# A change to a kernel

A Trainium2 kernel in raw Bass. Each change is traced through the code before it is run; then its result is given, and at the end why.

## The inputs

The reference program's inputs, by name, type and shape:

~~~text
L0_attn_x: float32 [1, 2048, 256]
L0_attn_W_qkv: float32 [2048, 256]
L0_attn_W_z: float32 [1024, 256]
L0_attn_W_b: float32 [16, 256]
L0_attn_W_a: float32 [16, 256]
L0_attn_W_out: float32 [256, 1024]
L0_attn_conv_w: float32 [2048, 1, 4]
L0_attn_dt_bias: float32 [16]
L0_attn_A_log: float32 [16]
L0_attn_norm_weight: float32 [64]
L0_ffn_norm_w: float32 [256]
L0_ffn_router_w: float32 [32, 256]
L0_ffn_w1: float32 [32, 256, 256]
L0_ffn_w2: float32 [32, 128, 256]
L0_ffn_sg: float32 [256, 256]
L0_ffn_su: float32 [256, 256]
L0_ffn_sd: float32 [256, 256]
~~~

## The kernel

This version passes the check below. Parts that the changes do not touch are left out, as marked.

~~~python
from contextlib import ExitStack
import concourse.bass as bass
from concourse import mybir
F32 = mybir.dt.float32
I32 = mybir.dt.int32
U32 = mybir.dt.uint32
ACT = mybir.ActivationFunctionType
ALU = mybir.AluOpType
X = mybir.AxisListType.X
P = 128
T, DIM = 2048, 256
KD = DIM // P
NB = T // P
NP = NB // 2
NK, NV, DH = 8, 16, 64
C = 64
KT = NK // 2
H = C // 2
TAPS = 4
QKV = 2 * NK * DH + NV * DH
ZD = NV * DH
UT = ZD // P
W2 = 2 * P
WX = W2 + TAPS - 1
RP = min(P, NB * NV)
RG = NB * NV // RP
E, I, TOPK = 32, 128, 4
EV = E + 2
UNIT = KD * 2 * I + DIM
STRIDE = T + P
WIDE = DIM + 2
TILES = TOPK * T // P + E - 1
SLOTS = 8
LN_EPS, EPS = 1e-5, 1e-6
MAGIC = 0x5F3759DF
POOL_STEPS = 22
EL = 5 + 2 * (H - 1)
ITEMS = [("shared", b) for b in range(NB)] + [("tile", j) for j in range(TILES)]
def weave(*threads):
    spots = [((k + 0.5) / len(t), n, k, item) for n, t in enumerate(threads) for k, item in enumerate(t)]
    return [s[3] for s in sorted(spots, key=lambda s: s[:3])]
def tiles_of(first, count):
    out = []
    for gg in range(first, first + count):
        out += [("proj", 2 * gg), ("mul", 2 * gg)]
        if gg > first:
            out += [("tap", gg - 1), ("silu", gg - 1)]
        out += [("proj", 2 * gg + 1), ("mul", 2 * gg + 1)]
    gg = first + count - 1
    return out + [("tap", gg), ("silu", gg)]
def chain_of(b):
    out = []
    for n in (2 * b, 2 * b + 1):
        out += [("ks", n), ("sd", n)]
        if n + 1 < 2 * NB:
            out += [("kqs", n + 1), ("ebload", n + 2)]
        out += [("r", n), ("u", n), ("ue", n), ("up", n), ("ku", n), ("su", n), ("au", n), ("oe", n)]
    return out
def tail_of(b):
    return [("osq", b), ("z", b, 0), ("nin", b), ("zs", b, 0), ("npow", b), ("z", b, 1), ("zs", b, 1), ("yn", b), ("yt", b, 0),
            ("yg", b, 0), ("yt", b, 1), ("yg", b, 1), ("op", b), ("x2", b), ("lnp", b), ("xin", b + 1), ("xn", b), ("rmp", b),
            ("hh", b), ("ht", b), ("rt", b), ("mx", b), ("ex", b), ("base", b), ("tk", b), ("rank", b), ("slot", b), ("send", b),
            ("blank", b + 2)]
def schedule():
    out = [("xload", 0), ("dload", 0), ("dload", 1), ("ebload", 0)]
    for p in range(NP + 2):
        q = p - 1
        built = 0 <= q < NP
        first = []
        if built:
            solve = [("nl", q)] + [("el", q, j) for j in range(H - 1)]
            first = weave(solve, tiles_of(8 * q + 4, 4) + [("vt", 2 * q), ("vx", 2 * q)])
            first += [("xt", q), ("pm", q), ("pe", q), ("tm", q), ("tc", q)]
            if q == 0:
                first += [("kqs", 0), ("ebload", 1)]
        chain, end = 2 * p - 3, 2 * p - 4
        out += weave(*(t for t in (first, chain_of(chain) if 0 <= chain < NB else [],
                                   tail_of(end) if 0 <= end < NB else []) if t))
        second = []
        if p < NP:
            second = [("xload", p + 1)] if p + 1 < NP else []
            second += tiles_of(8 * p, 4) + [("ss", p), ("kt", p, 0), ("ssq", p), ("rpow", p), ("kt", p, 1)]
            second += [("kn", p, 0), ("kn", p, 1), ("kb", p, 0), ("ke", p, 0), ("kb", p, 1), ("ke", p, 1)]
            for s in range(2):
                second += [("scan", 2 * p + s), ("kk", p, s), ("nt", p, s)]
            second += [("dload", 2 * p + 2), ("dload", 2 * p + 3), ("lx", p)]
        if built:
            second += [("vt", 2 * q + 1), ("vx", 2 * q + 1)]
        chain, end = 2 * p - 2, 2 * p - 3
        closing = tail_of(end) if 0 <= end < NB else []
        if p == NP + 1:
            closing = []
            step = 0
            for item in tail_of(end):
                closing.append(item)
                if item[0] in ("x2", "xn", "rt", "ex", "tk", "rank", "slot", "send") and step < NB - 3:
                    closing.append(("experts", step))
                    step += 1
            closing += [("lists", 0), ("experts", step), ("rows", 0), ("experts", step + 1), ("table", 0)]
            closing += [("experts", n) for n in range(step + 2, len(ITEMS) + 2)]
        out += weave(*(t for t in (second, chain_of(chain) if 0 <= chain < NB else [], closing) if t))
        if p == NP:
            out += [("early", 0)]
        if p == NP + 1:
            pass
    return out
SCHEDULE = schedule()
class Chain:
    def __init__(self, engine, sem):
        self.engine, self.sem, self.count = engine, sem, 0
    def done(self, instruction):
        self.count += 1
        instruction.then_inc(self.sem, 1)
        self.engine.wait_ge(self.sem, self.count)
def wait(engine, sem, value):
    if value > 0:
        engine.wait_ge(sem, value)
def gated_delta_moe(nc, x, w_qkv, w_z, w_ab, w_out, conv_w, dt_bias, a_log, head_w, ffn_w, w_router, w12, out):
    ctx = ExitStack()
    with ctx:
        def sem(name):
            return ctx.enter_context(nc.semaphore(name))
        def sb(name, *dims, dt=F32):
            t = ctx.enter_context(nc.sbuf_tensor(name, [P] + list(dims), dt))
            return t[(slice(None),) * (len(dims) + 1)]
        def region(name, size):
            whole, used = sb(name, size), [0]
            def carve(*dims):
                n = 1
                for d in dims:
                    n *= d
                a = whole[:, used[0]:used[0] + n]
                used[0] += n
                assert used[0] <= size, (name, used[0])
                names = "abcde"[:len(dims)]
                return a.rearrange(f"p ({' '.join(names)}) -> p {' '.join(names)}", **dict(zip(names, dims))) if len(dims) > 1 else a
            def rewind(at=0):
                used[0] = at
            def here():
                return used[0]
            return whole, carve, rewind, here
        base = nc.dram_tensor("base", (T, DIM), F32).ap()
        slotted = nc.dram_tensor("slotted", (E * STRIDE + P, WIDE), F32).ap()
        picked = nc.dram_tensor("picked", (TOPK * T, DIM), F32).ap()
        xtd = nc.dram_tensor("xtd", (KD, P, T + TAPS - 1), F32).ap()
        htd = nc.dram_tensor("htd", (KD, P, T), F32).ap()
        tab = nc.dram_tensor("tab", (4, NB * NV, P), F32).ap()
# ... lines 148 to 151 left out
        lx = carve(C, 2 * NV)
        nl = carve(H, H)
        tl = carve(H, H)
        tmp = carve(256)
# ... lines 156 to 161 left out
        at = carve(4, NV, C)
# ... lines 163 to 185 left out
        xt2 = hold(3, KD, WX)
# ... lines 187 to 213 left out
        before_me = sb("before_me", P)
        ones = sb("ones", P)
        parind = sb("parind", 2)
        kbm = sb("kbm", 2)
        notfirst = sb("notfirst", 1)
        zero3 = sb("zero3", TAPS - 1)
        mhalf = sb("mhalf", 16)
        beta, nbeta, dec = sb("beta", NB, NV), sb("nbeta", NB, NV), sb("dec", NB, NV)
        ec = sb("ec", NB, 2, KT, 2)
        bl = sb("bl", 2, NP, H)
        cw = sb("cw", QKV // P, TAPS)
        fw = sb("fw", DIM)
        wr = sb("wr", KD, E)
        hw = sb("hw", 1)
        rin = sb("rin", 32)
        rn = sb("rn", 4, 32)
        nrm = sb("nrm", 4, NV)
        small = sb("small", 24, 16)
        xin = sb("xin", DIM)
# ... lines 233 to 243 left out
        blank = sb("blank", WIDE)
# ... lines 245 to 248 left out
        ps = [ctx.enter_context(nc.psum_tensor(f"ps{n}", [P, 512], F32)) for n in range(8)]
        banks = [t[:, :] for t in ps]
        W = banks[0:3]
        W3, OA, OB, UA, UB = banks[3:8]
        O, U = (OA, OB), (UA, UB)
        s_in, s_w, s_pool, s_vch = (sem(n) for n in ("inputs_loaded", "weights_loaded", "pool_steps", "vector_steps"))
        s_xt = [sem(f"xt_loaded_{k}") for k in range(3)]
# ... lines 256 to 258 left out
        s_y = [sem(f"tile_rows_sent_{k}") for k in range(SLOTS)]
        s_f = [sem(f"picked_in_{k}") for k in range(4)]
        s_o = [sem(f"out_stored_{k}") for k in range(2)]
        s_acc = [sem(f"base_in_{k}") for k in range(2)]
        s_hts = [sem(f"hts_in_{k}") for k in range(2)]
        S = {n: sem(n) for n in (
            "consts", "xc_out", "xsq_out", "xn_out", "xt_t", "xt_out", "xt_stored", "ab_mm", "beta_tanh", "sp_in", "sp_exp", "sp_ln",
            "alog_exp", "gate_out", "sum_mm", "sum_exp", "tab_in", "tab_t", "tab_out", "tab_stored", "bl_in", "wo_out",
            "proj_mm", "mul_out", "tap", "silu_out", "sqr_out", "ss_mm", "ssq_out", "rn_out", "kt_mm", "kn_out", "kb_mm", "ke_out",
            "scan_out", "kk_mm", "at_out", "lx_out", "el", "xt_turned", "pm_mm", "pe_out", "tm_mm", "te_out", "vt_mm", "vx_out",
            "eb_in", "kqs_out", "ks_mm", "sd_out", "r_out", "u_mm", "ue_out", "up_out", "ku_mm", "s_out", "au_mm", "o_out",
            "osq_out", "nin_out", "npow_out", "yn_out", "z_mm", "zs_out", "yt_mm", "yg_out", "op_mm", "x_in", "x2_out", "ln_in",
            "ln_pow", "rms_in", "rms_pow", "h_out", "base_out", "base_stored", "h_t", "htb_in", "ht_stored", "rt_mm", "rt_in", "rt_exp",
            "hot_out", "rank_mm", "rank_in", "slot_out", "sent", "blank_sent", "rows_out", "rows_t", "table_out",
            "x_t", "ht_in", "up_mm", "silu_done", "act_out", "act_t", "act_in", "down_mm", "y_done", "fin_out")}
        def half(e):
            return slice(C * e, C * e + C)
        def bank_of(g):
            return W[(g % 8 + (0 if g % 16 >= 8 else 2)) % 3]
        def heads(ap, hp):
            return ap.rearrange("p (kt hp r) d -> p kt hp r d", kt=KT, hp=2)[:, :, hp, :, :]
        block = ctx.enter_context(nc.Block())
        @block.sync
        def _(sp):
# ... lines 283 to 288 left out
            by_rank = slotted[0:E * STRIDE, :].rearrange("(e r) w -> r e w", e=E)
            def blank_ranks(t):
                sp.wait_ge(S["blank_sent"], 16 * (t + 1))
                sp.dma_start(by_rank[t * P:(t + 1) * P, :, :],
                             blank.unsqueeze(1).broadcast_to([P, E, WIDE])).then_inc(S["blank_sent"], 16)
            sp.wait_ge(S["consts"], 2)
            sp.dma_start(slotted[E * STRIDE:E * STRIDE + P, :], blank).then_inc(S["blank_sent"], 16)
            sp.wait_ge(S["xt_out"], NB // 2)
            for k in range(KD):
                sp.dma_start(xtd[k, :, 0:TAPS - 1], zero3).then_inc(S["xt_stored"], 16)
                sp.dma_start(xtd[k, :, TAPS - 1:T + TAPS - 1], xts[:, k, :]).then_inc(S["xt_stored"], 16)
            sp.wait_ge(S["tab_out"], 4)
            sp.dma_start(tab.rearrange("q (g p) t -> p q g t", p=RP), rows8[0:RP, :, :, :]).then_inc(S["tab_stored"], 16)
            sp.wait_ge(S["tab_stored"], 16)
            for e in range(2):
                for kb in range(2):
                    at_ = C * e + H * kb
                    sp.dma_start(bl[at_:at_ + H, kb, :, :],
                                 tab[3, :, at_:at_ + H].rearrange("(p m) t -> m p t", p=NP)).then_inc(S["bl_in"], 16)
            sp.wait_ge(S["xt_stored"], 16 * 2 * KD)
            def stage(name, *ix):
                if name == "xload":
                    p, = ix
                    wait(sp, S["z_mm"], 4 * (p - 3) + 4)
                    wait(sp, S["proj_mm"], 16 * (p - 3) + 16)
                    sp.dma_start(xt2[:, p % 3, :, :], xtd[:, :, W2 * p:W2 * p + WX].rearrange("k p t -> p k t")).then_inc(s_xt[p % 3], 16)
                if name == "dload" and ix[0] < NB:
                    b, = ix
                    wait(sp, S["at_out"], 2 * (b - 2) + 2)
                    for e in range(2):
                        src = tab[0, b * NV:(b + 1) * NV, half(e)].unsqueeze(0).broadcast_to([C, NV, C])
                        sp.dma_start(decay[half(e), b % 2, :, :], src).then_inc(s_d[b % 2], 16)
                if name == "ebload" and ix[0] < 2 * NB:
                    n, = ix
                    b, e = n // 2, n % 2
                    wait(sp, S["kqs_out"], 2 * n)
                    for kind in range(2):
                        rows = tab[1 + kind, b * NV:(b + 1) * NV, half(e)].rearrange("(kt hp r) t -> hp kt r t", kt=KT, hp=2)
                        for hp in range(2):
                            for r in range(2):
                                sp.dma_start(eb[half(hp), kind, :, r, :],
                                             rows[hp, :, r, :].unsqueeze(0).broadcast_to([C, KT, C])).then_inc(S["eb_in"], 16)
                if name == "xin" and ix[0] < NB:
                    b, = ix
                    sp.wait_ge(S["x2_out"], b)
                    sp.dma_start(xin, x[b * P:(b + 1) * P, :]).then_inc(S["x_in"], 16)
                if name == "base":
                    b, = ix
                    sp.wait_ge(S["base_out"], b + 1)
                    sp.dma_start(base[b * P:(b + 1) * P, :], row[:, 2, :]).then_inc(S["base_stored"], 16)
                    sp.wait_ge(S["htb_in"], b + 1)
                    sp.dma_start(htd[:, :, b * P:(b + 1) * P].rearrange("k p t -> p k t"), htb).then_inc(S["ht_stored"], 16)
                    if b == NB - 1:
                        load_results(1, b, b + 1)
                if name == "blank" and ix[0] <= NB:
                    blank_ranks(ix[0])
                if name == "early":
                    sp.wait_ge(S["te_out"], 2 * NP)
                    sp.wait_ge(S["vt_mm"], 2 * NB)
                    sp.wait_ge(S["at_out"], 2 * NB)
                    load_experts(0)
                if name == "oe" and ix[0] == 2 * NB - 1:
                    sp.wait_ge(S["au_mm"], 2 * NB)
                    sp.wait_ge(S["s_out"], 2 * NB)
                    load_experts(1)
                    load_results(0, 0, NB - 1)
            def load_experts(k):
                lo, hi = parts[k][0] * UNIT, parts[k][1] * UNIT
                sp.dma_start(arena[:, lo:hi], w12[:, lo:hi]).then_inc(s_ew[k], 16)
            def load_results(k, lo, hi):
                sp.wait_ge(S["base_stored"], 16 * hi)
                sp.wait_ge(S["ht_stored"], 16 * hi)
                sp.dma_start(hts[:, :, lo * P:hi * P], htd[:, :, lo * P:hi * P].rearrange("k p t -> p k t")).then_inc(s_hts[k], 16)
                sp.dma_start(acc[:, lo:hi, :], base[lo * P:hi * P, :].rearrange("(b p) d -> p b d", p=P)).then_inc(s_acc[k], 16)
            blank_ranks(0)
            blank_ranks(1)
            for item in SCHEDULE:
                stage(*item)
            sp.wait_ge(S["table_out"], 1)
            sp.wait_ge(S["sent"], 16 * TOPK * NB)
            sp.wait_ge(S["blank_sent"], 16 * (NB + 2))
            for j in range(TILES):
                at_ = sp.value_load(table[0:1, 0, j:j + 1], min_val=0, max_val=E * STRIDE)
                wait(sp, s_y[j % SLOTS], 16 * (j // SLOTS))
                sp.dma_start(xrow[:, j % SLOTS, :], slotted[bass.ds(at_, P), :]).then_inc(s_x[j % SLOTS], 16)
            sp.wait_ge(S["down_mm"], len(ITEMS))
            for k in range(SLOTS):
                sp.wait_ge(s_y[k], 16 * ((TILES - 1 - k) // SLOTS + 1))
            rows = picked.rearrange("(b p k) d -> b p k d", k=TOPK, b=NB)
            for b in range(NB):
                wait(sp, S["fin_out"], b - 3)
                sp.dma_start(fin4[:, b % 4, :, :], rows[b]).then_inc(s_f[b % 4], 16)
            for k in range(2):
                sp.wait_ge(s_o[k], 16 * (NB // 2))
        def eliminate(engine, e, p, j):
            rows, cols = H - 1 - j, j + 1
            step = EL * p + 5 + 2 * j
            t = tmp[:, 0:rows * cols].rearrange("p (i k) -> p i k", i=rows)
            engine.wait_ge(S["el"], step)
            e.tensor_tensor(t, nl[:, j + 1:H, j:j + 1].broadcast_to([P, rows, cols]),
                            tl[:, j:j + 1, 0:cols].broadcast_to([P, rows, cols]), ALU.mult).then_inc(S["el"], 1)
            engine.wait_ge(S["el"], step + 1)
            e.tensor_tensor(tl[:, j + 1:H, 0:cols], tl[:, j + 1:H, 0:cols], t, ALU.add).then_inc(S["el"], 1)
        @block.gpsimd
        def _(pool):
            g = nc.gpsimd
            steps = [0]
            def build(ins):
                steps[0] += 1
                ins.then_inc(s_pool, 1)
                pool.wait_ge(s_pool, steps[0])
            def keep(ap, pattern, base_, mult, op=ALU.is_ge, fill=0.0):
                build(g.affine_select(out=ap, in_=ap, pattern=pattern, compare_op=op, fill=fill, base=base_, channel_multiplier=mult))
# ... lines 402 to 416 left out
            build(g.memset(parind, 1.0))
            keep(parind, [[-DH, 2]], 0, 1)
            keep(parind, [[DH, 2]], DH - 1, -1)
            build(g.memset(kbm, 0.0))
            for q in range(4):
                build(g.memset(kbm[H * q:H * q + H, q % 2:q % 2 + 1], 1.0))
            build(g.memset(delta, 0.0))
            for e in range(2):
                keep(delta.rearrange("p (h i) -> p h i", h=NV), [[0, NV], [-1, C]], -C * e, 1, ALU.not_equal, 1.0)
            build(g.memset(bl, 0.0))
            build(g.memset(mhalf, -0.5))
            build(g.memset(state, 0.0))
            build(g.iota(iota, pattern=[[1, E]], base=0, channel_multiplier=0, allow_small_or_imprecise_dtypes=True))
            build(g.memset(ones, 1.0))
            build(g.memset(before_me, 1.0))
            keep(before_me, [[1, P]], -1, -1)
            build(g.iota(expert_at, pattern=[[STRIDE, E]], base=0, channel_multiplier=0, allow_small_or_imprecise_dtypes=True))
            build(g.iota(lane[:, 0:1], pattern=[[1, 1]], base=0, channel_multiplier=1, allow_small_or_imprecise_dtypes=True))
            build(g.iota(dest, pattern=[[1, TOPK]], base=-P * TOPK, channel_multiplier=TOPK, allow_small_or_imprecise_dtypes=True))
            build(g.memset(cnt[:, 0, :], 0.0))
            build(g.memset(blank, 0.0))
            g.memset(blank[:, DIM + 1:DIM + 2], 1.0).then_inc(S["consts"], 1)
            def power(out_, in_, name):
                g.tensor_tensor(out_, in_, mhalf[:, 0:in_.shape[1]], ALU.pow).then_inc(S[name], 1)
            def stage(name, *ix):
                if name == "rpow":
                    p, = ix
                    pool.wait_ge(S["ssq_out"], p + 1)
                    wait(pool, S["yn_out"], 2 * (p - 3))
                    for k in range(2):
                        power(rn[:, p % 4, 16 * k:16 * k + 16], rin[:, 16 * k:16 * k + 16], "rn_out")
                if name == "nl":
                    p, = ix
                    pool.wait_ge(S["bl_in"], 64)
                    pool.wait_ge(S["lx_out"], p + 1)
                    wait(pool, S["tm_mm"], p)
                    wait(pool, S["xt_turned"], 2 * p)
                    at_ = EL * p
                    def scaled(k):
                        return bl[:, k, p, :].unsqueeze(2).broadcast_to([P, H, H])
                    g.tensor_tensor(nl, lx[:, 0:H, :], scaled(0), ALU.mult).then_inc(S["el"], 1)
                    g.tensor_tensor(tl, lx[:, H:C, :], scaled(1), ALU.mult).then_inc(S["el"], 1)
                    pool.wait_ge(S["el"], at_ + 2)
                    g.tensor_tensor(nl, nl, tl, ALU.add).then_inc(S["el"], 1)
                    pool.wait_ge(S["el"], at_ + 3)
                    flat = tl.rearrange("p a b -> p (a b)")
                    g.memset(flat, 0.0).then_inc(S["el"], 1)
                    pool.wait_ge(S["el"], at_ + 4)
                    g.memset(flat[:, 0:H * H:H + 1], 1.0).then_inc(S["el"], 1)
                if name == "el" and ix[1] < POOL_STEPS:
                    eliminate(pool, g, *ix)
                if name == "kqs":
                    n, = ix
                    b, e, p = n // 2, n % 2, n // 4
                    lo = C * (n % 4)
                    pool.wait_ge(S["eb_in"], 128 * (n + 1))
                    pool.wait_ge(S["ke_out"], b + 1)
                    wait(pool, S["ks_mm"], n - 1)
                    for kind in range(2):
                        to = C * (kind if e == 0 else 1 - kind)
# ... lines 477 to 479 left out
                if name == "sd":
                    n, = ix
                    pool.wait_ge(S["ks_mm"], n + 1)
                    wait(pool, S["s_out"], n)
                    pool.wait_ge(S["sum_exp"], 7)
                    g.tensor_tensor(state, state, ec[:, n // 2, n % 2, :, :].unsqueeze(3).broadcast_to([P, KT, 2, DH]),
                                    ALU.mult).then_inc(S["sd_out"], 1)
                if name == "npow":
                    b, = ix
                    pool.wait_ge(S["nin_out"], b + 1)
                    power(nrm[:, 1, :], nrm[:, 0, :], "npow_out")
                if name == "lnp":
                    b, = ix
                    pool.wait_ge(S["ln_in"], b + 1)
                    power(small[:, 18, 0:1], small[:, 19, 0:1], "ln_pow")
                if name == "rmp":
                    b, = ix
                    pool.wait_ge(S["rms_in"], b + 1)
                    power(small[:, 20, 0:1], small[:, 21, 0:1], "rms_pow")
                if name == "send":
                    b, = ix
                    pool.wait_ge(S["slot_out"], b + 1)
                    pool.wait_ge(S["blank_sent"], 16 * (b + 2))
                    for k in range(TOPK):
                        g.indirect_dma_start(out=slotted, out_offset=bass.IndirectOffsetOnAxis(ap=slots[:, k:k + 1], axis=0),
# ... lines 505 to 507 left out
            def experts(n):
                if n < 2 or ITEMS[n - 2][0] != "tile":
                    return
                j = ITEMS[n - 2][1]
                pool.wait_ge(S["y_done"], n - 1)
                to = xrow[:, j % SLOTS, DIM + 1:DIM + 2].bitcast(U32)
                g.indirect_dma_start(out=picked, out_offset=bass.IndirectOffsetOnAxis(ap=to, axis=0), in_=yrow[:, j % SLOTS, :],
                                     in_offset=None, bounds_check=TOPK * T - 1, oob_is_err=False).then_inc(s_y[j % SLOTS], 16)
# ... lines 516 to 518 left out
        def _(act):
# ... lines 520 to 548 left out
            def stage(name, *ix):
# ... lines 550 to 555 left out
                if name == "silu":
# ... lines 557 to 559 left out
                    if jj < 4:
                        wait(act, S["kqs_out"], 8 * (p - 1))
                        wait(act, S["kk_mm"], 2 * (p - 1))
                        dst = kqn[:, p % 2, 1 - jj // 2, 2 * (jj % 2):2 * (jj % 2) + 2, :]
                    else:
                        wait(act, S["vt_mm"], 4 * p)
                        dst = vraw[:, 2 * (jj - 4):2 * (jj - 3), :]
                    a.activation(dst, ca[:, gg % 2, :, :], ACT.Silu).then_inc(S["silu_out"], 1)
                    if jj < 4:
                        act.wait_ge(S["silu_out"], gg + 1)
                        wait(act, S["pm_mm"], p)
                        wait(act, S["lx_out"], p)
                        a.activation(sq[:, 2 * jj:2 * jj + 2, :], dst, ACT.Square).then_inc(S["sqr_out"], 1)
                if name == "ke":
# ... lines 574 to 577 left out
                if name == "tc":
                    p, = ix
                    turned = xt_.rearrange("p i m -> p m i")
                    act.wait_ge(S["xt_turned"], 2 * p + 2)
                    wait(act, S["u_mm"], 4 * p)
                    a.activation(tt[:, :, 0:H], turned, ACT.Copy, scale=kbm[:, 0:1])
                    for e in range(2):
                        own = slice(C * e + H, C * e + C)
                        a.activation(tt[own, :, H:C], turned[own], ACT.Copy)
                    act.wait_ge(S["tm_mm"], p + 1)
                    for k in range(2):
                        for e in range(2):
                            over = slice(C * e, C * e + H)
                            ins = a.activation(tt[over, NV * k:NV * k + NV, H:C], W[k][over, :].rearrange("p (m i) -> p m i", m=NV),
                                               ACT.Copy)
                        ins.then_inc(S["te_out"], 1)
                if name == "ue":
                    n, = ix
# ... lines 596 to 661 left out
        def _(dve):
            v = nc.vector
            done = Chain(dve, s_vch).done
            def rsqrt(y, value, tmp_, half_):
                done(v.tensor_scalar(tmp_.bitcast(I32), value.bitcast(I32), 1, None, ALU.logical_shift_right))
                done(v.tensor_scalar(y.bitcast(I32), tmp_.bitcast(I32), -1.0, float(MAGIC), ALU.mult, ALU.add))
                done(v.tensor_scalar(half_, value, -0.5, None, ALU.mult))
                for _ in range(3):
                    done(v.tensor_tensor(tmp_, y, y, ALU.mult))
                    done(v.tensor_tensor(tmp_, tmp_, half_, ALU.mult))
                    done(v.scalar_tensor_tensor(out=y, in0=tmp_, scalar=1.5, in1=y, op0=ALU.add, op1=ALU.mult))
# ... lines 673 to 675 left out
            done(v.tensor_scalar(mean, mean, 1.0 / DIM, None, ALU.mult))
            v.tensor_tensor(xc, xall, mean.unsqueeze(2).broadcast_to([P, NB, DIM]), ALU.subtract).then_inc(S["xc_out"], 1)
            dve.wait_ge(S["xsq_out"], 1)
            done(v.tensor_reduce(var, xsq.rearrange("p (b d) -> p b d", b=NB), X, ALU.add))
            done(v.tensor_scalar(var, var, 1.0 / DIM, LN_EPS, ALU.mult, ALU.add))
            rsqrt(rstd, var, t0, t1)
            v.tensor_tensor(xc, xc, rstd.unsqueeze(2).broadcast_to([P, NB, DIM]), ALU.mult).then_inc(S["xn_out"], 1)
            dve.wait_ge(S["ab_mm"], 1)
            dve.wait_ge(S["beta_tanh"], 1)
# ... lines 685 to 687 left out
            done(v.tensor_scalar(zn, za, -1.0, None, ALU.mult))
            v.tensor_tensor(zn, zn, za, ALU.min).then_inc(S["sp_in"], 1)
            done(v.tensor_scalar(beta, gb[:, 1, :, :], 0.5, 0.5, ALU.mult, ALU.add))
            v.tensor_scalar(nbeta, beta, -1.0, None, ALU.mult)
# ... lines 692 to 694 left out
            done(v.tensor_scalar(alg, alg, -1.0, None, ALU.mult))
            v.tensor_tensor(gb[:, 0, :, :], za, alg.unsqueeze(1).broadcast_to([P, NB, NV]), ALU.mult).then_inc(S["gate_out"], 1)
            dve.wait_ge(S["consts"], 1)
            dve.wait_ge(S["sum_exp"], 2)
# ... lines 699 to 712 left out
            def stage(name, *ix):
# ... lines 714 to 729 left out
                if name == "kn":
# ... lines 731 to 735 left out
                    v.tensor_tensor(ktok[:, b % 4, :, :], W[2 - 2 * s].rearrange("p (h d) -> p h d", h=NK),
                                    rn[:, p % 4, 8 * s:8 * s + 8].unsqueeze(2).broadcast_to([P, NK, DH]), ALU.mult).then_inc(S["kn_out"], 1)
                if name == "scan":
                    b, = ix
                    dve.wait_ge(s_d[b % 2], 32 * (b // 2 + 1))
                    d = decay[:, b % 2, :, :].rearrange("p h i -> p (h i)")
                    v.tensor_tensor_scan(d, d, delta, 0.0, ALU.mult, ALU.add).then_inc(S["scan_out"], 1)
                if name == "nt":
                    p, s = ix
                    b = 2 * p + s
                    dve.wait_ge(S["kk_mm"], b + 1)
                    dve.wait_ge(S["scan_out"], b + 1)
                    wait(dve, S["pm_mm"], p)
                    wait(dve, S["au_mm"], 2 * (b - 3))
                    for hp in range(2):
# ... lines 751 to 753 left out
                        v.tensor_tensor(to[:, s, :, hp, :, :], kq[:, :, 0, :].unsqueeze(2).broadcast_to([P, KT, 2, C]), d, ALU.mult)
                        v.tensor_tensor(heads(at[:, b % 4, :, :], hp), kq[:, :, 1, :].unsqueeze(2).broadcast_to([P, KT, 2, C]), d,
                                        ALU.mult).then_inc(S["at_out"], 1)
                if name == "lx":
                    p, = ix
                    dve.wait_ge(S["at_out"], 4 * p + 4)
                    wait(dve, S["tm_mm"], p)
                    wait(dve, S["te_out"], 2 * p)
                    v.transpose(lx, ntx).then_inc(S["lx_out"], 1)
                if name == "el" and ix[1] >= POOL_STEPS:
                    eliminate(dve, v, *ix)
                if name == "xt":
                    p, = ix
                    dve.wait_ge(S["el"], EL * (p + 1))
                    v.transpose(xt_, tl).then_inc(S["xt_turned"], 1)
                    v.transpose(xr, tl.rearrange("p i j -> p j i")).then_inc(S["xt_turned"], 1)
                if name == "pe":
                    p, = ix
                    dve.wait_ge(S["pm_mm"], p + 1)
                    for k in range(2):
                        v.tensor_tensor(pq[:, NV * k:NV * k + NV, :], W[1 + k].rearrange("p (m i) -> p m i", m=NV),
                                        nbeta[:, 2 * p + k, :].unsqueeze(2).broadcast_to([P, NV, H]), ALU.mult).then_inc(S["pe_out"], 1)
                if name == "vx":
                    b, = ix
                    dve.wait_ge(S["vt_mm"], 2 * b + 2)
                    for k in range(2):
                        src = W[(2, 0)[k] if b % 2 == 0 else 1 + k].rearrange("p (h d) -> p h d", h=NV // 2)
                        v.tensor_tensor(vx[:, b % 2, 8 * k:8 * k + 8, :], src,
                                        beta[:, b, 8 * k:8 * k + 8].unsqueeze(2).broadcast_to([P, NV // 2, DH]),
                                        ALU.mult).then_inc(S["vx_out"], 1)
                if name == "r":
                    n, = ix
                    b, e = n // 2, n % 2
                    dve.wait_ge(S["ks_mm"], n + 1)
                    dve.wait_ge(S["vx_out"], 2 * b + 2)
                    wait(dve, S["ku_mm"], n - 1)
                    for hp in range(2):
# ... lines 791 to 793 left out
                if name == "up":
# ... lines 795 to 797 left out
                    for hp in (1, 0):
# ... lines 799 to 801 left out
                        v.tensor_tensor(heads(rr[half(e)], hp), U[hp][half(e), :].rearrange("p (kt r d) -> p kt r d", kt=KT, r=2),
                                        scale.unsqueeze(3).broadcast_to([C, KT, 2, DH]), ALU.mult).then_inc(S["up_out"], 1)
                if name == "su":
                    n, = ix
# ... lines 806 to 818 left out
                if name == "yn":
# ... lines 820 to 825 left out
                    o = otok[:, b % 2, :, :]
                    v.tensor_tensor(o, o, nrm[:, 3, :].unsqueeze(2).broadcast_to([P, NV, DH]), ALU.mult).then_inc(S["yn_out"], 1)
                if name == "yg":
                    b, k = ix
# ... lines 830 to 898 left out
            def spread_tiles():
# ... lines 900 to 913 left out
                v.tensor_scalar(w_at, w_at, float((EV - E) * UNIT), None, ALU.add)
                v.tensor_scalar(row_at, row_at, float(E * STRIDE), None, ALU.min).then_inc(S["rows_out"], 1)
            def experts(n):
                if n < len(ITEMS):
# ... lines 918 to 922 left out
                if n >= 2:
# ... lines 924 to 926 left out
                    if kind == "shared":
                        dve.wait_ge(s_acc[max(0, j - NB + 2)], 16)
                        v.tensor_tensor(acc[:, j, :], y, acc[:, j, :], ALU.add).then_inc(S["y_done"], 1)
                    else:
# ... lines 931 to 944 left out
        def _(pe):
# ... lines 946 to 976 left out
            def stage(name, *ix):
                if name == "proj":
                    g, = ix
                    p, t, values = g // 16, g % 8, g % 16 >= 8
                    pe.wait_ge(s_xt[p % 3], 16 * (p // 3 + 1))
                    if t >= 3:
                        pe.wait_ge(S["tap"], 6 * ((g - 3) // 2) + 5 + (g - 3) % 2)
                    elif values:
                        if t == 0:
                            pe.wait_ge(S["at_out"], 4 * p + 4)
                        elif p > 0:
                            pe.wait_ge(S["vx_out"], 2 * (2 * p - 1) + t)
                        else:
                            pe.wait_ge(S["at_out"], 4 * p + 1 + t)
                    elif p > 0:
                        if t == 0:
                            pe.wait_ge(S["pe_out"], 2 * p)
                        else:
                            pe.wait_ge(S["te_out"], 2 * (p - 1) + t)
                    for k in range(KD):
                        m = (g % 16) * P
# ... lines 998 to 1032 left out
                if name == "kk":
# ... lines 1034 to 1036 left out
                    if s == 1:
                        pe.wait_ge(S["at_out"], 4 * p + 1)
                    for e in range(2):
                        lo = P * s + C * e
                        for kt in range(KT):
                            for hp in range(2):
                                to = W[(0, 1, 2, 0)[2 * s + hp]][half(e), P * kt:P * kt + P].rearrange("p (k i) -> p k i", k=2)
                                ins = mm(to, kqn[half(hp), p % 2, 0, kt, lo:lo + C], kqn[half(hp), p % 2, :, kt, lo:lo + C],
                                         start=True, stop=True)
                    ins.then_inc(S["kk_mm"], 1)
                if name == "pm":
                    p, = ix
                    pe.wait_ge(S["xt_turned"], 2 * p + 2)
                    pe.wait_ge(S["tap"], 6 * (8 * p + 7) + 6)
                    pe.wait_ge(S["vx_out"], 2 * (2 * p) + 1)
                    for m in range(2 * NV):
                        for e in range(2):
                            k = (m + NV * e) % (2 * NV)
                            ins = mm(W[1 + k // NV][C * e + H:C * e + C, H * (k % NV):H * (k % NV) + H],
                                     ntx[C * e:C * e + H, H:C, k], xr[C * e:C * e + H, :, k], start=True, stop=True)
                    ins.then_inc(S["pm_mm"], 1)
                if name == "tm":
                    p, = ix
                    pe.wait_ge(S["pe_out"], 2 * p + 2)
                    pe.wait_ge(S["vx_out"], 2 * (2 * p) + 2)
                    for m in range(2 * NV):
                        for e in range(2):
                            k = (m + NV * e) % (2 * NV)
                            ins = mm(W[k // NV][C * e:C * e + H, H * (k % NV):H * (k % NV) + H],
                                     pq[C * e + H:C * e + C, k, :], xt_[C * e + H:C * e + C, :, k], start=True, stop=True)
                    ins.then_inc(S["tm_mm"], 1)
                if name == "vt":
                    b, = ix
                    q, s = b // 2, b % 2
                    pe.wait_ge(S["silu_out"], 8 * q + 8)
                    for k in range(2):
                        if s == 0:
                            pe.wait_ge(S["tap"], 6 * (8 * q + 6 + k) + 6 - k)
                        elif q < NP - 1:
                            pe.wait_ge(S["at_out"], 4 * (q + 1) + 2 + k)
                        else:
                            pe.wait_ge(S["te_out"], 2 * q + 2)
                        for j in range(4):
                            ins = tr(W[(2, 0)[k] if s == 0 else 1 + k][:, P * j:P * j + P], vraw[:, 4 * k + j, P * s:P * s + P], ident)
                        ins.then_inc(S["vt_mm"], 1)
                if name == "ks":
                    n, = ix
# ... lines 1084 to 1100 left out
                if name == "u":
                    n, = ix
                    b, e = n // 2, n % 2
                    pe.wait_ge(S["r_out"], 2 * n + 2)
                    pe.wait_ge(S["te_out"], 2 * (n // 4) + 2)
                    for kt in range(KT):
                        for r in range(2):
# ... lines 1108 to 1123 left out
                if name == "au":
                    n, = ix
                    b, e = n // 2, n % 2
                    pe.wait_ge(S["at_out"], 2 * b + 2)
                    for kt in range(KT):
                        for r in range(2):
# ... lines 1130 to 1193 left out
            def experts(n):
# ... lines 1195 to 1204 left out
                if n < len(ITEMS):
# ... lines 1206 to 1208 left out
                    if kind == "shared":
                        pe.wait_ge(s_hts[max(0, j - NB + 2)], 16)
                        if n == 0:
                            pe.wait_ge(s_ew[0], 16)
# ... lines 1213 to 1249 left out
def kernel(L0_attn_x, L0_attn_W_qkv, L0_attn_W_z, L0_attn_W_b, L0_attn_W_a, L0_attn_W_out, L0_attn_conv_w, L0_attn_dt_bias,
# ... lines 1251 to 1254 left out
    def ktiles(w):
        w = np.asarray(w)
        return np.ascontiguousarray(w.reshape(w.shape[0] // P, P, w.shape[1]).transpose(1, 0, 2))
    def rows(w):
        w = np.asarray(w).reshape(-1)
        return np.ascontiguousarray(np.broadcast_to(w, (P, w.shape[0])))
# ... lines 1261 to 1264 left out
    arrays = {
# ... lines 1266 to 1273 left out
        "head_w": np.ascontiguousarray(np.tile(np.asarray(L0_attn_norm_weight), 2).reshape(P, 1)),
# ... lines 1275 to 1281 left out
    aps = [nc.dram_tensor(f"in_{n}", a.shape, F32, kind="ExternalInput").ap() for n, a in arrays.items()]
    out = nc.dram_tensor("out", (T, DIM), F32, kind="ExternalOutput").ap()
# ... lines 1284 to 1287 left out
~~~

## The check

Each version is built for the chip and then run in the instruction-level simulator with its race detector on. The run must end, and the outputs must be finite and agree with the reference within bounds. A version can fail by a data race, a semaphore race, a deadlock, NaN or inf, wrong values, a read of memory that it has not written, or a refusal by the build. The simulator fills memory that was never written with NaN and refuses most reads of bytes that still belong to an earlier tile.

## Change 1, to the kernel above

~~~diff
--- before.py
+++ after.py
@@ -33,8 +33,9 @@
 SLOTS = 8
 LN_EPS, EPS = 1e-5, 1e-6
 MAGIC = 0x5F3759DF
-POOL_STEPS = 22
-EL = 5 + 2 * (H - 1)
+SPLIT = 6
+EL = 2 * (H - 1)
+ER = 2 * (H - 1 - SPLIT)
 ITEMS = [("shared", b) for b in range(NB)] + [("tile", j) for j in range(TILES)]
 def weave(*threads):
     spots = [((k + 0.5) / len(t), n, k, item) for n, t in enumerate(threads) for k, item in enumerate(t)]
@@ -62,7 +63,7 @@
             ("hh", b), ("ht", b), ("rt", b), ("mx", b), ("ex", b), ("base", b), ("tk", b), ("rank", b), ("slot", b), ("send", b),
             ("blank", b + 2)]
 def schedule():
-    out = [("xload", 0), ("dload", 0), ("dload", 1), ("ebload", 0)]
+    out = [("dload", 0), ("dload", 1), ("ebload", 0)]
     for p in range(NP + 2):
         q = p - 1
         built = 0 <= q < NP
@@ -70,7 +71,7 @@
         if built:
             solve = [("nl", q)] + [("el", q, j) for j in range(H - 1)]
             first = weave(solve, tiles_of(8 * q + 4, 4) + [("vt", 2 * q), ("vx", 2 * q)])
-            first += [("xt", q), ("pm", q), ("pe", q), ("tm", q), ("tc", q)]
+            first += [("xt", q), ("tl", q + 1), ("pm", q), ("pe", q), ("tm", q), ("tc", q)]
             if q == 0:
                 first += [("kqs", 0), ("ebload", 1)]
         chain, end = 2 * p - 3, 2 * p - 4
@@ -84,6 +85,10 @@
             for s in range(2):
                 second += [("scan", 2 * p + s), ("kk", p, s), ("nt", p, s)]
             second += [("dload", 2 * p + 2), ("dload", 2 * p + 3), ("lx", p)]
+            if p < 2:
+                second += [("blank", p)]
+            if p == 0:
+                second += [("tl", 0)]
         if built:
             second += [("vt", 2 * q + 1), ("vx", 2 * q + 1)]
         chain, end = 2 * p - 2, 2 * p - 3
@@ -220,7 +225,7 @@
         mhalf = sb("mhalf", 16)
         beta, nbeta, dec = sb("beta", NB, NV), sb("nbeta", NB, NV), sb("dec", NB, NV)
         ec = sb("ec", NB, 2, KT, 2)
-        bl = sb("bl", 2, NP, H)
+        bl = sb("bl", NP, H)
         cw = sb("cw", QKV // P, TAPS)
         fw = sb("fw", DIM)
         wr = sb("wr", KD, E)
@@ -265,7 +270,7 @@
             "consts", "xc_out", "xsq_out", "xn_out", "xt_t", "xt_out", "xt_stored", "ab_mm", "beta_tanh", "sp_in", "sp_exp", "sp_ln",
             "alog_exp", "gate_out", "sum_mm", "sum_exp", "tab_in", "tab_t", "tab_out", "tab_stored", "bl_in", "wo_out",
             "proj_mm", "mul_out", "tap", "silu_out", "sqr_out", "ss_mm", "ssq_out", "rn_out", "kt_mm", "kn_out", "kb_mm", "ke_out",
-            "scan_out", "kk_mm", "at_out", "lx_out", "el", "xt_turned", "pm_mm", "pe_out", "tm_mm", "te_out", "vt_mm", "vx_out",
+            "scan_out", "kk_mm", "at_out", "lx_out", "nl_pool", "nl_dve", "tl_out", "el_pool", "el_dve", "xt_turned", "pm_mm", "pe_out", "tm_mm", "te_out", "vt_mm", "vx_out",
             "eb_in", "kqs_out", "ks_mm", "sd_out", "r_out", "u_mm", "ue_out", "up_out", "ku_mm", "s_out", "au_mm", "o_out",
             "osq_out", "nin_out", "npow_out", "yn_out", "z_mm", "zs_out", "yt_mm", "yg_out", "op_mm", "x_in", "x2_out", "ln_in",
             "ln_pow", "rms_in", "rms_pow", "h_out", "base_out", "base_stored", "h_t", "htb_in", "ht_stored", "rt_mm", "rt_in", "rt_exp",
@@ -297,15 +302,16 @@
             for k in range(KD):
                 sp.dma_start(xtd[k, :, 0:TAPS - 1], zero3).then_inc(S["xt_stored"], 16)
                 sp.dma_start(xtd[k, :, TAPS - 1:T + TAPS - 1], xts[:, k, :]).then_inc(S["xt_stored"], 16)
+            sp.wait_ge(S["xt_stored"], 16 * 2 * KD)
+            sp.dma_start(xt2[:, 0, :, :], xtd[:, :, 0:WX].rearrange("k p t -> p k t")).then_inc(s_xt[0], 16)
             sp.wait_ge(S["tab_out"], 4)
             sp.dma_start(tab.rearrange("q (g p) t -> p q g t", p=RP), rows8[0:RP, :, :, :]).then_inc(S["tab_stored"], 16)
             sp.wait_ge(S["tab_stored"], 16)
             for e in range(2):
                 for kb in range(2):
                     at_ = C * e + H * kb
-                    sp.dma_start(bl[at_:at_ + H, kb, :, :],
+                    sp.dma_start(bl[at_:at_ + H, :, :],
                                  tab[3, :, at_:at_ + H].rearrange("(p m) t -> m p t", p=NP)).then_inc(S["bl_in"], 16)
-            sp.wait_ge(S["xt_stored"], 16 * 2 * KD)
             def stage(name, *ix):
                 if name == "xload":
                     p, = ix
@@ -360,8 +366,6 @@
                 sp.wait_ge(S["ht_stored"], 16 * hi)
                 sp.dma_start(hts[:, :, lo * P:hi * P], htd[:, :, lo * P:hi * P].rearrange("k p t -> p k t")).then_inc(s_hts[k], 16)
                 sp.dma_start(acc[:, lo:hi, :], base[lo * P:hi * P, :].rearrange("(b p) d -> p b d", p=P)).then_inc(s_acc[k], 16)
-            blank_ranks(0)
-            blank_ranks(1)
             for item in SCHEDULE:
                 stage(*item)
             sp.wait_ge(S["table_out"], 1)
@@ -380,15 +384,19 @@
                 sp.dma_start(fin4[:, b % 4, :, :], rows[b]).then_inc(s_f[b % 4], 16)
             for k in range(2):
                 sp.wait_ge(s_o[k], 16 * (NB // 2))
-        def eliminate(engine, e, p, j):
-            rows, cols = H - 1 - j, j + 1
-            step = EL * p + 5 + 2 * j
-            t = tmp[:, 0:rows * cols].rearrange("p (i k) -> p i k", i=rows)
-            engine.wait_ge(S["el"], step)
+        def scale_rows(e, p, q):
+            at_ = slice(H * q, H * q + H)
+            return e.tensor_tensor(nl[at_], lx[at_, H * (q % 2):H * (q % 2) + H, :],
+                                   bl[at_, p, :].unsqueeze(2).broadcast_to([H, H, H]), ALU.mult)
+        def eliminate(engine, e, p, j, lo, hi, scratch, name, step):
+            rows, cols = H - 1 - j, hi - lo
+            t = scratch[:, 0:rows * cols].rearrange("p (i k) -> p i k", i=rows)
+            if step % (2 * (H - 1 - lo)):
+                engine.wait_ge(S[name], step)
             e.tensor_tensor(t, nl[:, j + 1:H, j:j + 1].broadcast_to([P, rows, cols]),
-                            tl[:, j:j + 1, 0:cols].broadcast_to([P, rows, cols]), ALU.mult).then_inc(S["el"], 1)
-            engine.wait_ge(S["el"], step + 1)
-            e.tensor_tensor(tl[:, j + 1:H, 0:cols], tl[:, j + 1:H, 0:cols], t, ALU.add).then_inc(S["el"], 1)
+                            tl[:, j:j + 1, lo:hi].broadcast_to([P, rows, cols]), ALU.mult).then_inc(S[name], 1)
+            engine.wait_ge(S[name], step + 1)
+            e.tensor_tensor(tl[:, j + 1:H, lo:hi], tl[:, j + 1:H, lo:hi], t, ALU.add).then_inc(S[name], 1)
         @block.gpsimd
         def _(pool):
             g = nc.gpsimd
@@ -423,7 +431,6 @@
             build(g.memset(delta, 0.0))
             for e in range(2):
                 keep(delta.rearrange("p (h i) -> p h i", h=NV), [[0, NV], [-1, C]], -C * e, 1, ALU.not_equal, 1.0)
-            build(g.memset(bl, 0.0))
             build(g.memset(mhalf, -0.5))
             build(g.memset(state, 0.0))
             build(g.iota(iota, pattern=[[1, E]], base=0, channel_multiplier=0, allow_small_or_imprecise_dtypes=True))
@@ -438,6 +445,13 @@
             g.memset(blank[:, DIM + 1:DIM + 2], 1.0).then_inc(S["consts"], 1)
             def power(out_, in_, name):
                 g.tensor_tensor(out_, in_, mhalf[:, 0:in_.shape[1]], ALU.pow).then_inc(S[name], 1)
+            def reset(p):
+                wait(pool, S["xt_turned"], 2 * p)
+                pool.wait_ge(S["lx_out"], max(p, 1))
+                flat = tl.rearrange("p a b -> p (a b)")
+                g.memset(flat, 0.0).then_inc(S["tl_out"], 1)
+                pool.wait_ge(S["tl_out"], 2 * p + 1)
+                g.memset(flat[:, 0:H * H:H + 1], 1.0).then_inc(S["tl_out"], 1)
             def stage(name, *ix):
                 if name == "rpow":
                     p, = ix
@@ -450,21 +464,19 @@
                     pool.wait_ge(S["bl_in"], 64)
                     pool.wait_ge(S["lx_out"], p + 1)
                     wait(pool, S["tm_mm"], p)
-                    wait(pool, S["xt_turned"], 2 * p)
-                    at_ = EL * p
-                    def scaled(k):
-                        return bl[:, k, p, :].unsqueeze(2).broadcast_to([P, H, H])
-                    g.tensor_tensor(nl, lx[:, 0:H, :], scaled(0), ALU.mult).then_inc(S["el"], 1)
-                    g.tensor_tensor(tl, lx[:, H:C, :], scaled(1), ALU.mult).then_inc(S["el"], 1)
-                    pool.wait_ge(S["el"], at_ + 2)
-                    g.tensor_tensor(nl, nl, tl, ALU.add).then_inc(S["el"], 1)
-                    pool.wait_ge(S["el"], at_ + 3)
-                    flat = tl.rearrange("p a b -> p (a b)")
-                    g.memset(flat, 0.0).then_inc(S["el"], 1)
-                    pool.wait_ge(S["el"], at_ + 4)
-                    g.memset(flat[:, 0:H * H:H + 1], 1.0).then_inc(S["el"], 1)
-                if name == "el" and ix[1] < POOL_STEPS:
-                    eliminate(pool, g, *ix)
+                    scale_rows(g, p, 0).then_inc(S["nl_pool"], 1)
+                    pool.wait_ge(S["nl_pool"], 2 * p + 1)
+                    scale_rows(g, p, 2).then_inc(S["nl_pool"], 1)
+                if name == "el":
+                    p, j = ix
+                    if j == 0:
+                        pool.wait_ge(S["nl_pool"], 2 * p + 2)
+                        pool.wait_ge(S["nl_dve"], 2 * p + 2)
+                        pool.wait_ge(S["tl_out"], 2 * p + 2)
+                    eliminate(pool, g, p, j, 0, min(SPLIT, j + 1), tmp, "el_pool", EL * p + 2 * j)
+                if name == "tl":
+                    p, = ix
+                    reset(p)
                 if name == "kqs":
                     n, = ix
                     b, e, p = n // 2, n % 2, n // 4
@@ -760,11 +772,24 @@
                     wait(dve, S["tm_mm"], p)
                     wait(dve, S["te_out"], 2 * p)
                     v.transpose(lx, ntx).then_inc(S["lx_out"], 1)
-                if name == "el" and ix[1] >= POOL_STEPS:
-                    eliminate(dve, v, *ix)
+                if name == "nl":
+                    p, = ix
+                    dve.wait_ge(S["bl_in"], 64)
+                    dve.wait_ge(S["lx_out"], p + 1)
+                    wait(dve, S["tm_mm"], p)
+                    for q in range(1, 4, 2):
+                        scale_rows(v, p, q).then_inc(S["nl_dve"], 1)
+                if name == "el" and ix[1] >= SPLIT:
+                    p, j = ix
+                    if j == SPLIT:
+                        dve.wait_ge(S["nl_pool"], 2 * p + 2)
+                        dve.wait_ge(S["nl_dve"], 2 * p + 2)
+                        dve.wait_ge(S["tl_out"], 2 * p + 2)
+                    eliminate(dve, v, p, j, SPLIT, j + 1, lx.rearrange("p a b -> p (a b)"), "el_dve", ER * p + 2 * (j - SPLIT))
                 if name == "xt":
                     p, = ix
-                    dve.wait_ge(S["el"], EL * (p + 1))
+                    dve.wait_ge(S["el_pool"], EL * (p + 1))
+                    dve.wait_ge(S["el_dve"], ER * (p + 1))
                     v.transpose(xt_, tl).then_inc(S["xt_turned"], 1)
                     v.transpose(xr, tl.rearrange("p i j -> p j i")).then_inc(S["xt_turned"], 1)
                 if name == "pe":
~~~

### Trace

1. Hunks in order.
- Constants: `POOL_STEPS` goes; `SPLIT = 6`, `EL = 62`, `ER = 50`.
- Schedule: `("xload", 0)` goes; `("tl", q + 1)` follows `("xt", q)`; `("blank", p)` for p < 2 and `("tl", 0)` follow `("lx", p)`.
- `bl` shrinks to `[P, NP, H]`.
- Semaphore `el` becomes `nl_pool`, `nl_dve`, `tl_out`, `el_pool`, `el_dve`.
- Sync: first `xt2` load and the `xt_stored` wait move ahead of the `tab` store; `bl` load loses `kb`; `blank_ranks(0)`, `(1)` leave the prologue.
- New `scale_rows`; `eliminate` takes a column range, scratch, semaphore and step.
- Pool: `memset(bl, 0.0)` goes; `reset` added; `nl` does quadrants 0 and 2; `el` does columns `0:min(SPLIT, j + 1)` in `tmp`.
- Vector: `nl` does quadrants 1 and 3; `el` does columns `SPLIT:j + 1` with `lx` as scratch; `xt` waits on both counts.

2. First `xt2` load. It stands behind `sp.wait_ge(S["xt_stored"], 16 * 2 * KD)` = 64, all four stores. For p = 0 the dropped `xload` waits were negative and skipped by `wait`. The carving of `xt2 = hold(3, KD, WX)` is left out, so aliasing with prologue buffers cannot be judged.

3. `bl`. Both readers wait `bl_in >= 64`. Partition group q reads `lx[at_, H * (q % 2):...]`, matching `kb = q % 2`, the only term that was non-zero before. All operands of `scale_rows` start on the same 32-partition quadrant, in SBUF, which is legal for both engines.

4. Blanks. Order on sync: spare block (16), `blank` 0 waits 16, `blank` 1 waits 32, `blank` 2 from `tail_of(0)` at p = 2 waits 48. `send` b waits `16 * (b + 2)`: 32 at b = 0, met by then. One DMA is in flight at a time and the total stays `16 * (NB + 2)` = 288.

5. Shapes and values. Pool scratch peaks at j = 5: rows 26 × cols 6 = 156 ≤ 256. Vector scratch: j = 18 gives 13 × 13 = 169 within `lx` (64 × 32). Columns `0:6` and `6:j + 1` are disjoint and cover `0:j + 1`; each column depends only on itself and `nl`. Columns ≥ 6 of rows > j are untouched for j < 6 in the old code as well, since `cols = j + 1`.

6. Counts. `el_pool` gains 2 × 31 = 62 per p, `el_dve` 2 × 25 = 50. The skip `step % (2 * (H - 1 - lo))` is zero only at j = 0 (Pool, modulus 62) and j = 6 (Vector, modulus 50). Does the skipped wait leave `tmp` unguarded? At p ≥ 1 Pool waits `tl_out >= 2p + 2`, from `reset(p)`, which waited `xt_turned >= 2p`, which followed `el_pool >= 62p`. The chain closes it.

7. `reset`. p = 0 waits `lx_out >= 1`, writes `tl_out` 1, 2. p = 1 waits `xt_turned >= 2`, both transposes that read `tl`. p = 8 waits `xt_turned >= 16`, `lx_out >= 8`, both reachable, and resets `tl` once more than needed. Does that late write hit a reused region? `early` waits `te_out >= 16`, `vt_mm`, `at_out` before `load_experts(0)` writes `arena`; none of these follows `tl_out` 18. Whether `tl` lies under `parts[0]` is left out; this is a possible race only. Every wait of `reset` points to an item earlier in `SCHEDULE`, so it adds no cycle.

8. Writing `nl` at p ≥ 1 against the previous elimination's reads of `nl`. Pool and Vector wait `tm_mm >= p`; `tm` follows `pe_out`, `pm_mm`, `xt_turned >= 2p`, and so both `el` counts. The removed `xt_turned` wait is implied.

9. `lx` as scratch: who reads it before? Pool's and Vector's `scale_rows`; at j = 6 Vector waits `nl_pool >= 2p + 2` and `nl_dve >= 2p + 2`. A later writer, `v.transpose(lx, ntx)` of p + 1, waits `tm_mm >= p + 1`, after `el_dve >= 50(p + 1)`. Vector's own read of `lx` in `nl` waits `lx_out >= p + 1`. These edges hold.

10. Two increments of `nl_dve` with no wait between: only the value `2p + 2` is awaited, and it needs both. The next pair comes after `tm_mm`, which follows those waits. `nl_pool >= 2p + 1` sits between Pool's two increments. No count can be met by different increments.

11. Concurrent access to `tl` and `nl`. Both engines only read `nl` during `el`. On `tl`, Pool step j writes rows `j + 1:32`, columns 0–5; Vector writes rows `j' + 1:32`, columns 6–j'. The element sets are disjoint but interleaved within each 32-element row, with no semaphore between the engines. By bytes nothing is shared; the Trainium skill does not say how finely the simulator's detector resolves strided patterns. The shared port of Vector and GpSimd is, per the Trainium skill page "SBUF — State Buffer", an exclusive lock that blocks and does not corrupt.

12. Same-engine reads in `eliminate`. The add waits `step + 1` for `t`; the next multiply waits `step` for the add that wrote row j and read `t`. Vector j = 7, p = 0: step 2, met after the j = 6 add. Last trip p = 7, j = 30: step 350 + 48 = 398, ending at 400 = `ER * 8`. Pool ends at 434 + 60 + 2 = 496 = `EL * 8`. At Vector j = 6 row 6, column 6 is the diagonal 1.0 from `reset`, covered by `tl_out >= 2p + 2`.

13. First write of `tl`. Previously Pool's first write of `tl` came after `bl_in >= 64` and `lx_out >= 1`; now `reset(0)` waits `lx_out >= 1` only. `lx` 0 waits `at_out >= 4`, after `scan`, after `dload`, which sync issues after `tab_stored >= 16`; the `tab` store has finished reading `rows8`. The `bl` loads touch only `tab` and `bl`. Any earlier tenant of those bytes drained by the `tab` store is therefore ordered before the memset.

14. Weighing. No fault certain on every schedule shows in the printed lines: counts agree, shapes fit, values match the old recurrence. Possible faults, all races: the extra `reset(8)` against the `arena` load if the regions alias (most likely), the earlier `xt2` load against prologue tenants, and the interleaved writes to `tl`. The first two depend on carving that is left out. The riskiest printed access is Vector's write into `lx` as scratch, closed by `dve.wait_ge(S["nl_pool"], 2 * p + 2)`. The forecast is a pass, with a data race as the main alternative.

Verdict before the run: it passes the check (chance of passing: 57 in 100).

### Result

The version failed with a data race.

~~~text
RaceCondition: Serialization hazard (Pool instruction with Q7 core 4 reading SBUF partitions 64-79 then Pool instruction with Q7 core 0 reading SBUF partitions 64-79): the earlier instruction completes at semaphore $227 >= 128 and engine Pool has only waited for $227 >= 64 when the current instruction issues; two Q7 cores both reading, or both writing, the same 16 SBUF partitions at the same time can corrupt data and hang the Pool engine (seen on trn2 hardware). Make the Pool engine wait for the earlier instruction's completion before it issues the current one.
Earlier instruction:
I-2499 :  PL DMACopy out=[dt.float32@slotted_set:[[258, 69760], [1, 258]]] in=[dt.float32@hr_set+774:[[1032, 128], [1, 258]], dt.uint32@slots_set+3:[[4, 128], [1, 1]], R[Pool_last_index_2497]] queue=qPoolDynamic mode=Copy oob_is_err=True cce_op=AluOpType.bypass single_packet=False ant_dge_precooked=False  update:S[sent]+=16
Current instruction:
I-2505 :  PL TensorTensor wait:S[nl_pool]>=5 out=[dt.float32@arena_set+1679360:[[26112, 32], [1, 1024]]] in=[dt.float32@arena_set+1677312:[[26112, 32], [1, 1024]], dt.float32@bl_set+16448:[[256, 32], [1, 32], [0, 32]]] op=AluOpType.mult  update:S[nl_pool]++1
~~~

## Trying a fix

The message pairs the indirect DMA of `send` with `slots_set+3`, so k = 3, against the Pool multiply that waited `nl_pool >= 5`, so `scale_rows(g, p, 2)` at p = 2. Four sends of 16 make `sent` 64 after b = 0 and 128 after b = 1; `send` 1 precedes `nl` 2 in `SCHEDULE`, and Pool has waited only for 64. The multiply starts at partition 64, so its core 0 reads partitions 64-79, which core 4 reads for the DMA. The added quadrant-2 line set it off. Pool needs the old core-to-partition mapping or waits on both sides of that multiply against every full-height neighbour. Giving quadrant 2 to Vector needs neither. Pool keeps quadrant 0, and both readers' counts change. The nonzero-start `kbm` memsets are already waited through `build`.

~~~diff
--- before.py
+++ after.py
@@ -466,11 +466,9 @@
                     wait(pool, S["tm_mm"], p)
                     scale_rows(g, p, 0).then_inc(S["nl_pool"], 1)
-                    pool.wait_ge(S["nl_pool"], 2 * p + 1)
-                    scale_rows(g, p, 2).then_inc(S["nl_pool"], 1)
                 if name == "el":
                     p, j = ix
                     if j == 0:
-                        pool.wait_ge(S["nl_pool"], 2 * p + 2)
-                        pool.wait_ge(S["nl_dve"], 2 * p + 2)
+                        pool.wait_ge(S["nl_pool"], p + 1)
+                        pool.wait_ge(S["nl_dve"], 3 * p + 3)
                         pool.wait_ge(S["tl_out"], 2 * p + 2)
                     eliminate(pool, g, p, j, 0, min(SPLIT, j + 1), tmp, "el_pool", EL * p + 2 * j)
@@ -778,11 +776,11 @@
                     dve.wait_ge(S["lx_out"], p + 1)
                     wait(dve, S["tm_mm"], p)
-                    for q in range(1, 4, 2):
+                    for q in range(1, 4):
                         scale_rows(v, p, q).then_inc(S["nl_dve"], 1)
                 if name == "el" and ix[1] >= SPLIT:
                     p, j = ix
                     if j == SPLIT:
-                        dve.wait_ge(S["nl_pool"], 2 * p + 2)
-                        dve.wait_ge(S["nl_dve"], 2 * p + 2)
+                        dve.wait_ge(S["nl_pool"], p + 1)
+                        dve.wait_ge(S["nl_dve"], 3 * p + 3)
                         dve.wait_ge(S["tl_out"], 2 * p + 2)
                     eliminate(dve, v, p, j, SPLIT, j + 1, lx.rearrange("p a b -> p (a b)"), "el_dve", ER * p + 2 * (j - SPLIT))
~~~

Pool's scaling now starts at partition 0, where cores 0 and 1 own partitions 0-31 in every full-height neighbour. Vector's three multiplies wait for the same `lx_out` and `tm_mm`, and the counts reach `p + 1` and `3 * p + 3`; no new space is used. The run stopped at p = 2, so later faults may be hidden: chiefly the surplus `reset(8)`, whose `tl` the message's offsets place near `nl` in the arena, against the expert load. A pass is somewhat more likely than not. Chance of passing: 66 in 100.

The patched version passed the check.

The run confirms that moving the quadrant-2 multiply to Vector cures the reported hazard, and that the counts `p + 1` and `3 * p + 3` close without deadlock or wrong values; the patched version was not run on a chip. It gives up half of Pool's share: Pool now scales one quadrant and Vector three. The surplus `reset(8)` from `("tl", q + 1)` at q = 7 remains surplus work; the check reported nothing there.

## Why change 1 failed

The deciding rule comes from the message: two Q7 cores must not both read, or both write, the same 16 partitions at once. The Trainium skill page "GPSIMD Engine Reference" states that consecutive Pool instructions are no barrier between cores. Before the change, every multiply of `nl` covered all 128 partitions from 0, so each core kept its own 16, whatever DMA was still in flight. By the message, a chip can corrupt data or hang.

The trace in hindsight. Step 3 closed on "All operands of `scale_rows` start on the same 32-partition quadrant, in SBUF, which is legal for both engines". It assumed that a legal Pool operand behaves like one starting at 0, and never asked which core serves partitions 64-95. Step 10 read `nl_pool >= 2p + 1` only as a count. No step listed Pool's neighbours of `nl`, and the printed waits of `nl` do not include `sent`. Pool's wait for 64 stands in no printed line; the message supplies it. With it, step 14's "No fault certain on every schedule shows in the printed lines" is false, and so is its choice of Vector's write into `lx` as the riskiest printed access: the start at partition 64 and the sends are both printed.

The counts of steps 4 to 7 and 12 recount correctly. The patched version keeps the three accesses that step 14 named as possible races (`reset(8)`, the earlier `xt2` load, the interleaved `tl` writes); the check reported none there.

To carry over. When a change gives a Pool compute instruction an operand that starts at a partition other than 0, count its Q7 cores from that start and list the Pool instructions around it, indirect DMAs included, in which another core reads partitions that it reads, or writes partitions that it writes. Either Pool waits, by a wait or an explicit drain, for the completion of the earlier one of each such pair before it issues the later, or the operand starts at partition 0 as before the change, with the operands of those instructions starting there too, or the work goes to another engine.
